# A change to a kernel

A Trainium2 kernel in raw Bass. Each change is traced through the code before it is run; then its result is given, and at the end why.

## The inputs

From the reference program:

~~~python
kernel_name = 'mk_decoder_preln_d2_seqx_r8_4beb38'
~~~

The reference program's inputs, by name, type and shape:

~~~text
x: float32 [4, 256, 256]
ctx_512: float32 [4, 1601, 64]
L0_attn_Wk: float32 [256, 256]
L0_attn_Wv: float32 [256, 256]
L0_attn_Wr: float32 [256, 256]
L0_attn_Wo: float32 [256, 256]
L0_attn_time_decay: float32 [16, 16]
L0_attn_time_first: float32 [16, 16]
L0_xattn_Wq: float32 [2048, 256]
L0_xattn_w_kc_q: float32 [16, 128, 192]
L0_xattn_w_kc_kv: float32 [16, 128, 64]
L0_xattn_W_qr: float32 [16, 192, 64]
L0_xattn_W_kr: float32 [16, 64, 64]
L0_xattn_Wo: float32 [256, 2048]
L0_ffn_gate_weight: float32 [8, 256]
L0_ffn_w1: float32 [8, 256, 256]
L0_ffn_w2: float32 [8, 256, 256]
L1_attn_w_qkv: float32 [3072, 256]
L1_attn_w_o: float32 [256, 2048]
L1_attn_qn_g: float32 [128]
L1_attn_qn_b: float32 [128]
L1_attn_kn_g: float32 [128]
L1_attn_kn_b: float32 [128]
L1_xattn_Wq: float32 [256, 256]
L1_xattn_Wkv_expand: float32 [512, 64]
L1_xattn_Wout: float32 [256, 256]
L1_ffn_router_w: float32 [16, 256]
L1_ffn_router_bias: float32 [16]
L1_ffn_Wu: float32 [16, 256, 128]
L1_ffn_Wg: float32 [16, 256, 128]
L1_ffn_Wd: float32 [16, 128, 256]
L1_ffn_Su: float32 [1, 256, 256]
L1_ffn_Sg: float32 [1, 256, 256]
L1_ffn_Sd: float32 [1, 256, 256]
~~~

## The kernel

This version passes the check below. Parts that the changes do not touch are left out, as marked.

~~~python
from contextlib import ExitStack
import numpy as np
import concourse.bass as bass
from concourse import mybir
P = 128
F32 = mybir.dt.float32
F32R = mybir.dt.float32r
BF16 = mybir.dt.bfloat16
U32 = mybir.dt.uint32
IndirectOffsetOnAxis = bass.IndirectOffsetOnAxis
ALU = mybir.AluOpType
ACT = mybir.ActivationFunctionType
AX = mybir.AxisListType.X
LN_EPS = 1e-5
B, T, C = 4, 256, 256
NT = B * T // P
KC = C // P
HALF = 512
L = 1601
LT = (L + P - 1) // P
LREST = L - (LT - 1) * P
D = 64
H = 16
PAIRS = H // 2
# ... lines 25 to 34 left out
class PsumBanks:
    def __init__(self, psum, filled, emptied):
        self.psum, self.filled_sem, self.emptied_sem = psum, filled, emptied
        self.jobs, self.order, self.count = {}, [], {e: 0 for e in emptied}
        self.taken = {e: 0 for e in emptied}
        self.base, self.first = 0, 0
    def start_at(self, bank):
        self.base, self.first = len(self.order), bank
    def claim(self, key, by):
        assert key not in self.jobs, key
        self.count[by] += 1
        self.jobs[key] = (len(self.order), by, self.count[by], (self.first + len(self.order) - self.base) % 8,
                          self.order[-8] if len(self.order) - self.base >= 8 else None)
        self.order.append(key)
        return self.bank(key)
    def bank(self, key):
        n = self.jobs[key][3]
        return self.psum[:, n * 512:(n + 1) * 512]
    def earlier(self, key):
        return self.jobs[key][4]
    def filled(self, key):
        return self.filled_sem, self.jobs[key][0] + 1
    def emptied(self, key):
        by, n = self.jobs[key][1:3]
        return self.emptied_sem[by], n
    def take(self, key, by):
        self.taken[by] += 1
        assert self.jobs[key][1:3] == (by, self.taken[by]), (key, self.jobs[key], self.taken)
        return self.bank(key)
def decoder(nc, x, ctx_512, L0_attn_Wk, L0_attn_Wv, L0_attn_Wr, L0_attn_Wo, L0_attn_time_decay, L0_attn_time_first,
# ... lines 65 to 69 left out
    with ExitStack() as ctx:
# ... lines 71 to 76 left out
        ident = sb("ident", [P, P])
# ... lines 78 to 92 left out
        PS = ctx.enter_context(nc.psum_tensor("PS", [P, 8 * 512], F32))
# ... lines 94 to 109 left out
        DUP = at("DUP", 192768, [P, LT, 2 * D])
# ... lines 111 to 132 left out
        KH = [at("KH0", 65536, [P, L + 1], F32R), at("KH1", 78400, [P, L + 1], F32R)]
        KL = [at("KL0", 71968, [P, L + 1], F32R), at("KL1", 145152, [P, L + 1], F32R)]
# ... lines 135 to 254 left out
        filled = sem("bank_filled")
        emptied = {"act": sem("bank_emptied_by_act"), "dve": sem("bank_emptied_by_dve"),
                   "act_turned": sem("turned_bank_emptied_by_act"),
                   "dve_shared": sem("shared_bank_emptied_by_dve")}
        banks = PsumBanks(PS, filled, emptied)
# ... lines 260 to 269 left out
        q_moved = [sem("query_low_parts_moved_even"), sem("query_low_parts_moved_odd")]
# ... lines 271 to 280 left out
        w1_split = sem("folded_query_weights_split")
# ... lines 282 to 303 left out
        phase_ended = sem("phase_ended")
# ... lines 305 to 321 left out
        q_high = sem("query_high_parts")
        dup_ready = sem("kv_duplicated")
        kt_full = sem("keys_turned")
        kh_ready = sem("key_high_parts")
        kl_ready = sem("key_low_parts")
        rows_set = sem("key_pads_set")
# ... lines 328 to 334 left out
        qm_ready = sem("maximum_rows_ready")
# ... lines 336 to 338 left out
        ctx_read = sem("context_moved_out")
        acc_step = sem("weights_added_by_pool")
        sum_full = sem("weight_sums_filled")
        norm_done = sem("context_normalised")
# ... lines 343 to 358 left out
        UNITS = B * PAIRS
# ... lines 360 to 362 left out
        FRONT, BACK = range(0, 6), range(6, LT)
        CTX_BANK = PS[:, 7 * 512:8 * 512]
        def keys_due(u):
            b, p = divmod(u, PAIRS)
            return (b + 1, p // 2) if p % 2 == 0 and b < B - 1 else None
        AHEAD = 4
# ... lines 369 to 375 stand in the diff
            ST_ITEMS += [("block", LT * u + lt) for lt in BACK]
            ST_ITEMS += [("maxima", u + 1)] if u + 1 < UNITS else []
            ST_ITEMS += [("keys", *keys_due(u))] if keys_due(u) else []
            ST_ITEMS += [("sums", u - 1)] if u else []
        ST_ITEMS += [("sums", UNITS - 1)]
        ST_AT = {item: n for n, item in enumerate(ST_ITEMS)}
# ... lines 382 to 384 left out
        def plain_banks(n):
# ... lines 386 to 392 stand in the diff
        NEXT0 = [range(GROUP0[e] + 1 if e else 0, GROUP0[min(e + 1, E0 - 1)] + 1) for e in range(E0)]
# ... lines 394 to 401 left out
        def ended(eng, n):
            eng.drain().then_inc(phase_ended, 1)
            eng.wait_ge(phase_ended, 4 * n)
        @block.tensor
        def _(pe):
            def begin(key, by):
                ps = banks.claim(key, by)
                if banks.earlier(key) is not None:
                    pe.wait_ge(*banks.emptied(banks.earlier(key)))
                return ps
            def mm(o, a, b, start=True, stop=True, **kw):
                return nc.tensor.matmul(o, a, b, start=start, stop=stop, **kw)
            def turn(key, by, parts):
                ps = begin(key, by)
                c = 0
                for a in parts:
                    r, w = a.shape
                    last = nc.tensor.transpose(ps[0:w, c:c + r], a, ident[0:r, 0:r])
# ... lines 420 to 497 left out
            for p in range(PAIRS):
                ps = begin(("w2", p), "act")
                for c, (whole, rest) in enumerate(((0, P), (QW // 2, 32))):
                    o = 256 * c
                    nc.tensor.transpose(ps[:, o:o + P], W2E[:, p, whole:whole + P], ident[:, :])
                    for s in range(2):
                        rows = slice(s * D, (s + 1) * D)
                        last = mm(ps[rows, o + P + s * D:o + P + (s + 1) * D], W2E[rows, p, rest:rest + D], ident[rows, rows])
                last.then_inc(filled, 1)
            turn_x(1)
            ended(pe, 1)
            def z_jobs(n):
                p, half = n // 2, n % 2
                pe.wait_ge(w1_split, p + 1)
                for j in range(3):
                    ps = begin(("z", p, half, j), "dve")
# ... lines 514 to 516 left out
            def q_job(n):
                p, half, s = n // 2, n % 2, n % 2
                pe.wait_ge(*banks.emptied(("z", p, half, 2)))
                ps = begin(("q", p, half), "dve")
                for c, r in enumerate((zc, zs)):
                    mm(ps[0:64, :], W2[:, p, c, 0:64], r[:, s, 0, :], c == 0, False, skip_group_check=True)
                    mm(ps[64:128, :], W2[:, p, c, 64:128], r[:, s, 1, :], c == 0, False, skip_group_check=True)
# ... lines 524 to 536 stand in the diff
                    pe.wait_ge(*st_freed(n - 3))
                return st_bank(*item)
            def keys(b, q):
                pe.wait_ge(dup_ready, 2 * (b + 1))
                ps = st_begin("keys", b, q)
                for i, lt in enumerate(range(4 * q, min(4 * q + 4, LT))):
                    w = P if lt < LT - 1 else LREST
                    last = nc.tensor.transpose(ps[:, i * P:i * P + w], DUP[0:w, lt, :], ident[0:w, 0:w])
                last.then_inc(kt_full, 1)
            def plain_scores(n):
# ... lines 547 to 559 stand in the diff
                              KH[b % 2][h * D:(h + 1) * D, k0:k0 + HALF])
# ... lines 561 to 569 stand in the diff
                        last = mm(ps[:, a:a + 66], QALL[:, p, b, h, st * P:(st + 1) * P], KH[b % 2][:, 3 * HALF:3 * HALF + 66])
                last.then_inc(tail_full, 1)
            def turn_maxima(u):
                pe.wait_ge(mx_ready, u + 1)
                ps = st_begin("maxima", u)
                nc.tensor.transpose(ps[0:4, 0:P], nm[u % 2][:, :], ident[:, :]).then_inc(mt_full, 1)
            def turned_scores(u, blocks):
                b, p = divmod(u, PAIRS)
                if blocks is FRONT:
                    pe.wait_ge(qh_moved[u % 2], 32 * (u // 2 + 1))
                    pe.wait_ge(qm_ready, u + 1)
                for lt in blocks:
                    w = P if lt < LT - 1 else LREST + 1
                    ps = st_begin("block", LT * u + lt)[0:w, :]
                    mm(ps, KH[b % 2][:, lt * P:lt * P + w], QALL[:, p, b, :, :], True, False)
                    mm(ps, KL[b % 2][0:68, lt * P:lt * P + w], QM[u % 2][0:68, :], False, True).then_inc(st_full, 1)
            def context(u, blocks):
                b = u // PAIRS
                if u >= 1:
                    pe.wait_ge(ctx_read, u)
                for lt in blocks:
                    c, j = divmod(lt, 2)
                    w = P if lt < LT - 1 else LREST
                    pe.wait_ge(p_ready, LT * u + lt + 1)
                    for h in range(2):
                        last = mm(CTX_BANK[h * D:(h + 1) * D, 0:T], KVR[0:w, b, lt, :],
                                  PW[c][0:w, j * HALF + h * T:j * HALF + (h + 1) * T], lt == 0, lt == LT - 1)
                    if j == 1 or lt == LT - 1:
                        last.then_inc(ctx_part, 1)
            def weight_sums(u):
                pe.wait_ge(acc_step, ADDS * (u + 1))
                ps = st_begin("sums", u)
# ... lines 602 to 609 stand in the diff
            turn_maxima(0)
            for n in range(PLAINS, PLAINS + AHEAD):
                plain_scores(n)
            for u in range(UNITS):
                middle, late, after = plains_after(u)
                turned_scores(u, FRONT)
                if u + 1 < UNITS:
# ... lines 617 to 622 left out
                if u + 1 < UNITS:
                    turn_maxima(u + 1)
                if keys_due(u):
                    keys(*keys_due(u))
                if u >= 1:
                    weight_sums(u - 1)
                context(u, range(LT))
                for n in after:
                    plain_scores(n)
            pe.drain().then_inc(phase_ended, 1)
            banks.start_at(3)
            def attended(t):
                if t == 0:
                    pe.wait_ge(nat_read, PLAINS * UNITS)
                if t == 4:
                    pe.wait_ge(ctx_read, UNITS)
                pe.wait_ge(norm_done, PAIRS * (t // 2 + 1))
                out_product(("xo", t), [(CTX[:, p, t * P:(t + 1) * P], U[:, p, :]) for p in range(PAIRS)])
            def turn_half(g):
                pe.wait_ge(hn_ready, NT * 2 + 4 * (g + 1))
                for kc in range(KC):
                    turn(("ht", 2, g, kc), "act" if g or kc else "dve",
                         [HN[2][:, 4 * g + i, kc * P:(kc + 1) * P] for i in range(4)])
            def logits0(g):
                for kc in range(KC):
                    pe.wait_ge(*banks.emptied(("ht", 2, g, kc)))
                ps = begin(("logits0", g), "dve")
# ... lines 650 to 654 left out
            def rank0():
                pe.wait_ge(mask_ready, NT - 1)
                ps = begin("rank0", "dve")
# ... lines 658 to 663 left out
            def up0(e):
# ... lines 665 to 667 left out
                ps = begin(("u0", e), "act")
# ... lines 669 to 673 left out
            def down0(e):
                pe.wait_ge(*banks.emptied(("u0", e)))
                ps = begin(("d0", e), "dve")
# ... lines 677 to 688 left out
            weight_sums(UNITS - 1)
# ... lines 690 to 707 left out
            for e in range(E0 + 1):
# ... lines 709 to 711 left out
                    up0(e)
# ... lines 713 to 719 stand in the diff
                for kc in range(KC):
# ... lines 721 to 725 left out
            for n in range(6 * NT):
                qkv(n)
                t, g = n // 6, n % 6
                if g < 5 and 5 * t + g >= 4:
# ... lines 730 to 736 stand in the diff
                        score(k, units[k])
# ... lines 738 to 752 left out
            def a_score(n, unit):
                b, g, st = unit
                tok = slice((2 * b + st) * P, (2 * b + st + 1) * P)
                nk = P * (st + 1)
                for i in range(st + 1):
                    ps = begin(("a", "s", n, i), "act")
# ... lines 759 to 765 left out
            def a_use(n, unit):
                b, g, st = unit
                ps = begin(("a", "o", n), "dve")
# ... lines 769 to 771 left out
            def latents():
# ... lines 773 to 777 left out
                for ct in range(KC):
                    for g in range(2):
                        pe.wait_ge(*banks.emptied(("ylat", g)))
                        ps = begin(("yk", ct, g), "act")
                        mm(ps, y_kvT[:, ct * P:(ct + 1) * P], y_latT[:, 2 * g:2 * g + 2, :]).then_inc(filled, 1)
                for b in range(B):
                    ps = begin(("yv", b), "act")
# ... lines 785 to 789 left out
            for t in range(NT):
                if t == 4:
                    latents()
                if t % 2 == 0:
# ... lines 794 to 800 stand in the diff
            def y_score(n, unit):
                b, ct, hg, st = unit
                tok = slice((2 * b + st) * P, (2 * b + st + 1) * P)
# ... lines 804 to 806 left out
                both = [begin(("y", "s", n, i), "act") for i in range(2)]
                for ps in both:
                    mask(ps, st, 2)
                for i, ps in enumerate(both):
                    rows = slice(32 * (2 * hg + i), 32 * (2 * hg + i + 1))
# ... lines 812 to 814 left out
            def y_use(n, unit):
                b, ct, hg, st = unit
                ps = begin(("y", "o", n), "dve")
# ... lines 818 to 879 left out
            def tile_down(j):
                pe.wait_ge(*banks.emptied(("eh", j)))
                ps = begin(("ey", j), "act")
# ... lines 883 to 910 left out
                    tile_down(j - 2)
# ... lines 912 to 918 stand in the diff
            def link(ins):
                steps[0] += 1
                ins.then_inc(act_step, 1)
                act.wait_ge(act_step, steps[0])
            def copy_out(key, dst, src=None):
                ps = banks.take(key, "act")
                act.wait_ge(*banks.filled(key))
                nc.scalar.activation(dst, src(ps) if src else ps, ACT.Copy).then_inc(emptied["act"], 1)
# ... lines 927 to 957 left out
            for ct in range(KC):
                for half in range(2):
                    cols = slice(half * HALF, (half + 1) * HALF)
# ... lines 961 to 963 left out
                    nc.scalar.activation(first, first, ACT.Copy, scale=r_tf[:, ct:ct + 1]).then_inc(w_exp, 1)
                if ct == 0:
                    guarded(0)
            for ct in range(KC):
                for half in range(2):
                    cols = slice(half * HALF, (half + 1) * HALF)
                    ps = banks.take(("kvr", 2, ct, half), "act")
                    act.wait_ge(*banks.filled(("kvr", 2, ct, half)))
                    nc.scalar.activation(r_sig[:, ct, cols], ps, ACT.Sigmoid).then_inc(emptied["act"], 1)
# ... lines 973 to 982 left out
            for g in range(4):
                ps = banks.take(("w2t", g), "act")
                act.wait_ge(*banks.filled(("w2t", g)))
                src = ps[:, 0:2 * QW].rearrange("p (i q) -> p i q", i=2)
                nc.scalar.activation(W2E[:, 2 * g:2 * g + 2, 0:QW], src, ACT.Copy)
                nc.scalar.activation(W2E[:, 2 * g:2 * g + 2, QW:QW + 32], src[:, :, 0:32], ACT.Copy).then_inc(emptied["act"], 1)
            for g in range(4):
                copy_out(("u", g), U[:, 2 * g:2 * g + 2, :])
            def folded(pairs):
                for p in pairs:
                    ps = banks.take(("w2", p), "act")
                    act.wait_ge(*banks.filled(("w2", p)))
                    src = ps.rearrange("p (c w) -> p c w", c=2)
                    nc.scalar.activation(W2[:, p, :, 0:P], src[:, :, 0:P], ACT.Copy)
                    nc.scalar.activation(W2[0:D, p, :, P:P + D], src[0:D, :, P:P + D], ACT.Copy)
                    nc.scalar.activation(W2[D:P, p, :, P + D:256], src[D:P, :, P + D:256], ACT.Copy).then_inc(emptied["act"], 1)
# ... lines 999 to 1002 left out
            folded(range(4, PAIRS))
            for g in range(2):
                for kc in range(KC):
                    act.wait_ge(*banks.filled(("ht", 1, g, kc)))
                    nc.scalar.activation(z_HTh[:, g, kc, :], banks.bank(("ht", 1, g, kc)), ACT.Copy).then_inc(x_high1, 1)
# ... lines 1008 to 1021 stand in the diff
                for lt in blocks:
                    c, j = divmod(lt, 2)
# ... lines 1024 to 1026 left out
                    rows = P if c < 6 else LREST
                    act.wait_ge(st_full, LT * u + lt + 1)
                    nc.scalar.activation(PW[c][0:rows, j * HALF:(j + 1) * HALF], st_bank("block", LT * u + lt)[0:rows, :],
                                         ACT.Exp).then_inc(p_ready, 1)
            def context_out(u):
# ... lines 1032 to 1039 stand in the diff
                if keys_due(u):
                    keys(*keys_due(u))
                context_out(u)
            act.drain().then_inc(phase_ended, 1)
# ... lines 1044 to 1060 left out
            for e in range(E0):
# ... lines 1062 to 1064 left out
                ps = banks.take(("u0", e), "act")
# ... lines 1066 to 1068 left out
                nc.scalar.activation(f_hT[:, e % 2, :], ps[:, 0:KC * CAP0], ACT.Gelu).then_inc(emptied["act"], 1)
# ... lines 1070 to 1076 stand in the diff
            def scaled(n):
                act.wait_ge(hinv_ready, n + 1)
                act.wait_ge(m_sum, n + 1)
                for h in range(4):
                    m1 = a_m1[:, n % 6, h * P:(h + 1) * P]
                    ins = nc.scalar.activation(m1, m1, ACT.Copy, scale=a_ss[:, n % 4, h:h + 1])
                ins.then_inc(m_scaled, 1)
            for n in range(5 * NT + 4):
                if n < 5 * NT:
# ... lines 1086 to 1089 left out
                    nc.scalar.activation(a_sq[:, n % 2, :], banks.bank(key), ACT.Square).then_inc(sq_ready, 1)
# ... lines 1091 to 1096 left out
                if n % 5 == 0 and n >= 5 and n <= 5 * NT:
# ... lines 1098 to 1104 stand in the diff
                        m = k - 3
# ... lines 1106 to 1108 left out
                        ps = banks.take(key, "act_turned")
                        act.wait_ge(*banks.filled(key))
                        nc.scalar.activation(s_pt[:, m % 2, 0, :], ps, ACT.Copy).then_inc(emptied["act_turned"], 1)
                    if k < len(units):
# ... lines 1113 to 1118 left out
                        for i in range(4 // per):
                            ps = banks.take((tag, "s", k, i), "act")
# ... lines 1121 to 1135 left out
            act.wait_ge(v_cleared, 1)
# ... lines 1137 to 1143 stand in the diff
            softmax_units("y", Y_UNITS, len(A_UNITS), 0.25)
# ... lines 1145 to 1152 left out
            for n in range(4):
                ps = banks.take(("su", n), "act")
                act.wait_ge(*banks.filled(("su", n)))
                nc.scalar.activation(e_su[:, n, :], ps, ACT.Silu).then_inc(emptied["act"], 1)
            def gate(j):
# ... lines 1158 to 1160 left out
                nc.scalar.activation(e_st[:, j % 2, :], banks.bank(("eu", j))[:, 0:P], ACT.Silu).then_inc(tile_silu, 1)
# ... lines 1162 to 1169 left out
            for j in range(TILES1 + 2):
# ... lines 1171 to 1174 left out
                if 0 <= j - 2:
# ... lines 1176 to 1182 stand in the diff
            def link(ins):
                steps[0] += 1
                ins.then_inc(dve_step, 1)
                dve.wait_ge(dve_step, steps[0])
            V = nc.vector
            def copy_out(key, dst, src=None):
                ps = banks.take(key, "dve")
                dve.wait_ge(*banks.filled(key))
                V.tensor_copy(dst, src(ps) if src else ps).then_inc(emptied["dve"], 1)
            def normalise(k, g, before=None):
# ... lines 1193 to 1205 left out
                for t in tiles:
                    V.tensor_scalar(HN[k][:, t, :], X[:, t, :], mv[:, t, 0:1], rstd[:, t:t + 1],
                                    ALU.subtract, ALU.mult).then_inc(hn_ready, 1)
# ... lines 1209 to 1224 left out
            def weighted(ct, half):
                cols = slice(half * HALF, (half + 1) * HALF)
# ... lines 1227 to 1229 left out
                V.tensor_tensor(r_wv[:, ct, cols], r_w[:, ct, cols], ps, ALU.mult).then_inc(emptied["dve"], 1)
# ... lines 1231 to 1234 left out
            for ct in range(KC):
                for half in range(2):
                    cols = slice(half * HALF, (half + 1) * HALF)
# ... lines 1238 to 1241 left out
                    V.tensor_scalar(r_w[:, ct, cols], ps, -10.0, 10.0, ALU.max, ALU.min).then_inc(emptied["dve"], 1)
# ... lines 1243 to 1254 left out
            for g in range(2):
                for kc in range(KC):
                    ps = banks.take(("ht", 1, g, kc), "dve")
                    dve.wait_ge(x_high1, KC * g + kc + 1)
                    dve.wait_ge(*banks.filled(("ht", 1, g, KC - 1)))
                    V.tensor_tensor(z_HTl[:, g, kc, :], ps, z_HTh[:, g, kc, :].bitcast(F32), ALU.subtract).then_inc(emptied["dve"], 1)
            ended(dve, 1)
            dve.wait_ge(rope_loaded, 32)
            def rotate(n):
                p, half, s = n // 2, n % 2, n % 2
                for j in range(3):
                    key = ("z", p, half, j)
                    ps = banks.take(key, "dve")
# ... lines 1268 to 1272 left out
            def lows(n):
                p, half, s = n // 2, n % 2, n % 2
                ps = banks.take(("q", p, half), "dve")
                dve.wait_ge(q_high, 2 * (n + 1))
                if n >= 2:
                    dve.wait_ge(q_moved[s], 32 * (n // 2))
                for i in range(2):
                    rows = slice(i * D, (i + 1) * D)
                    hi = QALL[rows, p, 2 * half:2 * half + 2, i, :].bitcast(F32)
                    ins = V.tensor_tensor(qlo[s][rows, :].rearrange("p (b t) -> p b t", b=2),
                                          ps[rows, :].rearrange("p (b t) -> p b t", b=2), hi, ALU.subtract)
                ins.then_inc(emptied["dve"], 1)
            rotate(0)
# ... lines 1286 to 1293 stand in the diff
                cols = slice(q * HALF, q * HALF + w)
                V.tensor_tensor(KL[b % 2][0:D, cols], st_bank("keys", b, q)[0:D, 0:w], KH[b % 2][0:D, cols].bitcast(F32),
                                ALU.subtract).then_inc(kl_ready, 1)
            def maxima(n):
# ... lines 1298 to 1303 left out
            def tail_maxima(u):
# ... lines 1305 to 1307 left out
                src = st_bank("tail", u).rearrange("p (h s c) -> p h s c", h=2, s=2)[:, :, :, 0:LREST]
# ... lines 1309 to 1316 left out
            def maximum_rows(u):
                dve.wait_ge(mt_full, u + 1)
                if u >= 2:
                    dve.wait_ge(st_full, LT * (u - 1))
                V.tensor_tensor(QM[u % 2][64:68, :].rearrange("p (j t) -> p j t", j=4),
                                st_bank("maxima", u)[0:4, 0:P].unsqueeze(1).to_broadcast([4, 4, P]),
                                ident[0:4, 0:4].unsqueeze(2).to_broadcast([4, 4, P]), ALU.mult).then_inc(qm_ready, 1)
            def normalised(u):
                b, p = divmod(u, PAIRS)
# ... lines 1326 to 1328 left out
                dve.wait_ge(inv_ready, u + 1)
# ... lines 1330 to 1337 stand in the diff
            all_maxima(0)
            maximum_rows(0)
            for n in range(PLAINS, PLAINS + AHEAD):
                maxima(n)
            for u in range(UNITS):
                middle, late, after = plains_after(u)
                if u + 1 < UNITS:
                    tail_maxima(u + 1)
                for n in middle:
                    maxima(n)
                if u + 1 < UNITS:
                    all_maxima(u + 1)
                for n in late:
                    maxima(n)
                if u + 1 < UNITS:
                    maximum_rows(u + 1)
                if keys_due(u):
                    keys(*keys_due(u))
                if u >= 1:
                    normalised(u - 1)
                for n in after:
                    maxima(n)
            dve.drain().then_inc(phase_ended, 1)
            def attended(t):
                if t == 2:
                    normalised(UNITS - 1)
# ... lines 1364 to 1387 left out
            V.tensor_tensor(f_b[:, :, 0:E0], f_l[:, :, 0:E0], bcast(f_mx[:, 0, :], E0), ALU.subtract).then_inc(e_shift, 1)
# ... lines 1389 to 1412 left out
            def centre(kc):
                for g in range(5):
                    dve.wait_ge(*banks.emptied(("awT", kc, g)))
                for h in (0, 10):
# ... lines 1417 to 1420 left out
                    link(V.tensor_tensor(qk, qk, mu.unsqueeze(2).to_broadcast([P, 10, P]), ALU.subtract))
# ... lines 1422 to 1430 left out
            for e in range(E0 + 1):
# ... lines 1432 to 1434 left out
                if e >= 1:
                    ps = banks.take(("d0", e - 1), "dve")
# ... lines 1437 to 1439 left out
                    V.tensor_copy(f_y[:, (e - 1) % 3, :], ps[0:CAP0 // 2, :]).then_inc(emptied["dve"], 1)
# ... lines 1441 to 1447 stand in the diff
                return a_m1[:, n % 6, :].rearrange("p (h d) -> p h d", h=4)
            def parts(n):
                i, s = n % 5 // 4, n // 5 % 2
                key = ("qkv", n // 5, n % 5)
                ps = banks.take(key, "dve")
# ... lines 1453 to 1470 left out
                    V.reciprocal(a_ss[:, (n - 1) % 4, :], a_ss[:, (n - 1) % 4, :]).then_inc(hinv_ready, 1)
# ... lines 1472 to 1478 stand in the diff
                        per, nk = heads_in_bank(tag, units[k]), P * (units[k][-1] + 1)
                        for i in range(4 // per):
                            key = (tag, "s", k, i)
                            dve.wait_ge(*banks.filled(key))
                            ins = V.tensor_reduce(s_mx[:, k % 3, i * per:(i + 1) * per],
                                                  banks.bank(key)[:, 0:per * nk].rearrange("p (h k) -> p h k", h=per), AX, ALU.max)
# ... lines 1485 to 1497 left out
            def a_after(n, unit):
                b, g, st = unit
# ... lines 1500 to 1506 stand in the diff
# ... lines 1507 to 1511 left out
            def hidden(n):
                half, it = divmod(n, 2)
                ps = banks.take(("sg", n), "dve_shared")
# ... lines 1515 to 1518 left out
            logits = [half_of(banks.take(("logits1", half), "dve_shared")[:, 0:NT * E1].rearrange("p (t e) -> p t e", t=NT), half)
# ... lines 1520 to 1524 left out
            first_choice(slice(0, NT), E1, f_b, e_oh[:, 0, :, :], 1)
            link(V.scalar_tensor_tensor(f_b[:, :, :], e_oh[:, 0, :, :], NEG, f_b[:, :, :], ALU.mult, ALU.add))
            first_choice(slice(0, NT), E1, f_b, e_oh[:, 1, :, :], 1)
# ... lines 1528 to 1531 left out
            for half in range(2):
                V.tensor_tensor(half_of(f_e, half), logits[half], bcast(half_of(f_mx[:, 0, :], half), E1),
                                ALU.subtract).then_inc(emptied["dve_shared"], 1)
            hidden(0)
            ps = banks.take("rank1", "dve")
# ... lines 1537 to 1578 left out
            def gated_tile(j):
                ps = banks.take(("eu", j), "dve")
# ... lines 1581 to 1597 left out
            for t in range(NT):
                dve.wait_ge(*banks.emptied(("sd", t)))
                dve.wait_ge(both_back[t], 32)
# ... lines 1601 to 1607 stand in the diff
            steps = [0]
            def link(ins):
                steps[0] += 1
                ins.then_inc(pool_step, 1)
                pool.wait_ge(pool_step, steps[0])
# ... lines 1613 to 1615 left out
            G.memset(KVR[:, :, LT - 1, :], 0.0).then_inc(kv_cleared, 1)
# ... lines 1617 to 1621 left out
            pool.drain().then_inc(decay_set, 1)
# ... lines 1623 to 1629 left out
            def split(p):
                wide, narrow = slice(0, 2 * P), slice(2 * P, 3 * P)
                src = W1[:, :, 3 * P * p:3 * P * (p + 1)].rearrange("p k (h q) -> p k h q", h=2)
                high, low = ([w[:, :, cols].rearrange("p k (h q) -> p k h q", h=2) for cols in (wide, narrow)] for w in z_w[p])
# ... lines 1634 to 1636 left out
                for i in range(2):
                    ins = G.tensor_tensor(low[i], parts[i], high[i].bitcast(F32), ALU.subtract)
                ins.then_inc(w1_split, 1)
            pool.wait_ge(*banks.emptied(("w1", H - 1)))
            split(0)
            ended(pool, 1)
# ... lines 1643 to 1648 left out
            def doubled(b):
                for s in range(2):
                    G.tensor_copy(DUP[:, :, s * D:(s + 1) * D], KVR[:, b, :, :]).then_inc(dup_ready, 1)
            pool.wait_ge(kv_loaded, 16 * (2 * B + 2))
            for p in range(1, PAIRS):
                if p == PAIRS - 1:
                    pool.wait_ge(*banks.filled(("z", 0, 1, 2)))
                split(p)
# ... lines 1657 to 1668 stand in the diff
                    if i > 0:
# ... lines 1670 to 1678 left out
                pool.wait_ge(p_ready, LT * (u + 1))
                G.tensor_tensor(WS[u % 2][0:LREST, :], WS[u % 2][0:LREST, :], PW[6][0:LREST, :], ALU.add).then_inc(acc_step, 1)
            for u in range(UNITS):
# ... lines 1682 to 1688 stand in the diff
            pool.wait_ge(*banks.emptied(("xo", NT - 1)))
            def head_tables(i, s):
# ... lines 1691 to 1699 left out
                pool.drain().then_inc(tables_ready, 1)
# ... lines 1701 to 1703 left out
            pool.drain().then_inc(slots_cleared, 1)
# ... lines 1705 to 1714 left out
                pool.wait_ge(res_sent[i], 16 * len(range(i, E0, 3)))
# ... lines 1716 to 1722 stand in the diff
            def biased(n):
# ... lines 1724 to 1727 left out
            for n in range(5 * NT + 2):
                if n < 5 * NT:
# ... lines 1730 to 1736 stand in the diff
                pool.wait_ge(si_ready, base_n + n + 1)
# ... lines 1738 to 1747 left out
            for n, unit in enumerate(A_UNITS):
# ... lines 1749 to 1755 stand in the diff
            link(G.memset(y_wop[:, :, :, :], 0.0))
# ... lines 1757 to 1765 left out
                pool.wait_ge(tile_sent[i], 16 * len(range(i, TILES1, 4)))
# ... lines 1767 to 1773 stand in the diff
            ov = out.rearrange("b (t p) c -> (b t) p c", p=P)
            sp.dma_start(ident[:, :], ident_c).then_inc(consts_loaded, 16)
# ... lines 1776 to 1801 left out
            for b in range(B):
                whole = (LT - 1) * P
                sp.dma_start(KVR[:, b, 0:LT - 1, :], ctx_512[b, 0:whole, :].rearrange("(t p) d -> p t d", p=P)).then_inc(kv_loaded, 16)
                sp.dma_start(KVR[0:LREST, b, LT - 1, :], ctx_512[b, whole:L, :]).then_inc(kv_loaded, 16)
            for n in range(2 * PAIRS):
                p, half, s = n // 2, n % 2, n % 2
                sp.wait_ge(*banks.emptied(("q", p, half)))
                for i in range(2):
                    o = slice((1 - i) * D, (2 - i) * D)
                    sp.dma_start(QALL[o, p, 2 * half:2 * half + 2, i, :].bitcast(F32),
# ... lines 1812 to 1818 stand in the diff
                    sp.wait_ge(st_full, LT * (u - 1))
# ... lines 1820 to 1826 stand in the diff
            sp.dma_start(f_w1[:, :, :, :], L0_ffn_w1.rearrange("e (k p) i -> p e k i", p=P)).then_inc(moe0_loaded, 16)
# ... lines 1828 to 1833 left out
            for i, a in enumerate((L1_attn_qn_g, L1_attn_qn_b, L1_attn_kn_g, L1_attn_kn_b)):
# ... lines 1835 to 1841 left out
            for e in range(E0):
# ... lines 1843 to 1849 stand in the diff
            sp.dma_start(y_wo[:, :, :], L1_xattn_Wout.rearrange("(o p) i -> p o i", p=P)).then_inc(lat_loaded, 16)
            sp.dma_start(y_wkv[:, :, :], L1_xattn_Wkv_expand.rearrange("(o p) i -> p o i", p=P)).then_inc(lat_loaded, 16)
# ... lines 1852 to 1858 stand in the diff
            sp.dma_start(m_wd[:, E1:E1X, :], L1_ffn_Sd[0].rearrange("(s i) c -> i s c", i=P)).then_inc(moe1_loaded, 16)
            def up_weights(a, z):
                for i, w in enumerate((L1_ffn_Wu, L1_ffn_Wg)):
# ... lines 1862 to 1870 left out
            for i, w in enumerate((L1_ffn_Su, L1_ffn_Sg)):
# ... lines 1872 to 1944 left out
~~~

## The check

Each version is built for the chip and then run in the instruction-level simulator with its race detector on. The run must end, and the outputs must be finite and agree with the reference within bounds. A version can fail by a data race, a semaphore race, a deadlock, NaN or inf, wrong values, a read of memory that it has not written, or a refusal by the build. The simulator fills memory that was never written with NaN and refuses most reads of bytes that still belong to an earlier tile.

## Change 1, to the kernel above

~~~diff
--- before.py
+++ after.py
@@ -369,7 +369,7 @@
         def plains_after(u):
             return [[n for n in range(PLAINS * (u + 1) + a, PLAINS * (u + 1) + z) if n < PLAINS * UNITS]
                     for a, z in ((4, 6), (6, 8), (8, 10))]
-        ST_ITEMS = [("keys", 0, q) for q in range(4)] + [("tail", 0), ("maxima", 0)]
+        ST_ITEMS = [("tail", 0), ("maxima", 0)]
         for u in range(UNITS):
             ST_ITEMS += [("block", LT * u + lt) for lt in FRONT]
             ST_ITEMS += [("tail", u + 1)] if u + 1 < UNITS else []
@@ -386,7 +386,7 @@
             return PS[:, (3 + 2 * (n % 2)) * 512:(5 + 2 * (n % 2)) * 512]
         def st_freed(n):
             kind, *at_ = ST_ITEMS[n]
-            return {"keys": lambda: (kl_ready, 4 * at_[0] + at_[1] + 1), "maxima": lambda: (qm_ready, at_[0] + 1),
+            return {"keys": lambda: (kl_ready, 4 * (at_[0] - 1) + at_[1] + 1), "maxima": lambda: (qm_ready, at_[0] + 1),
                     "block": lambda: (p_ready, at_[0] + 1), "tail": lambda: (tail_read, at_[0] + 1),
                     "sums": lambda: (norm_done, at_[0] + 1)}[kind]()
         GROUP0 = [((e + 1) * CAP0 - 1) // (2 * P) for e in range(E0)]
@@ -524,13 +524,24 @@
                 for c, r in enumerate((zc, zs)):
                     last = mm(ps, W2[:, p, c, 128:256], r[:, s, 2, :], False, c == 1, skip_group_check=True)
                 last.then_inc(filled, 1)
+            def first_keys():
+                pe.wait_ge(dup_ready, 2)
+                for q in range(4):
+                    ps = begin(("k", q), "dve")
+                    for i, lt in enumerate(range(4 * q, min(4 * q + 4, LT))):
+                        w = P if lt < LT - 1 else LREST
+                        last = nc.tensor.transpose(ps[:, i * P:i * P + w], DUP[0:w, lt, :], ident[0:w, 0:w])
+                    last.then_inc(filled, 1)
             wait_ht(1)
+            banks.start_at(len(banks.order) % 8 + 4)
             z_jobs(0)
             for n in range(2 * PAIRS):
                 if n + 1 < 2 * PAIRS:
                     z_jobs(n + 1)
+                if n == 2 * PAIRS - 2:
+                    first_keys()
                 q_job(n)
-            ended(pe, 2)
+            assert banks.jobs[("q", PAIRS - 1, 1)][3] == 7
             def st_begin(*item):
                 n = ST_AT[item]
                 if n >= 3:
@@ -547,13 +558,14 @@
                 u, i = divmod(n, PLAINS)
                 b, p = divmod(u, PAIRS)
                 if n == 0:
-                    pe.wait_ge(rows_set, 1)
-                    for s in range(2):
-                        pe.wait_ge(q_moved[s], 32 * PAIRS)
+                    pe.wait_ge(q_high, 2 * (2 * PAIRS - 1))
+                    pe.wait_ge(*banks.emptied(("k", 2)))
+                if n == 1:
+                    pe.wait_ge(*banks.emptied(("q", PAIRS - 1, 0)))
                 if n >= 2:
                     pe.wait_ge(nat_read, n - 1)
-                if p == 0:
-                    pe.wait_ge(kl_ready, 4 * b + i % 3 + 1)
+                if p == 0 and b > 0:
+                    pe.wait_ge(kl_ready, 4 * (b - 1) + i % 3 + 1)
                 for h in range(2):
                     st, k0 = i // 3, i % 3 * HALF
                     last = mm(plain_banks(n)[:, h * 512:(h + 1) * 512], QALL[h * D:(h + 1) * D, p, b, h, st * P:(st + 1) * P],
@@ -561,9 +573,15 @@
                 last.then_inc(nat_full, 1)
             def plain_tail(u):
                 b, p = divmod(u, PAIRS)
+                if u == 0:
+                    pe.wait_ge(*banks.emptied(("q", PAIRS - 1, 1)))
+                    pe.wait_ge(rows_set, 1)
+                    for s in range(2):
+                        pe.wait_ge(q_moved[s], 32 * PAIRS)
                 ps = st_begin("tail", u)
-                if p == 0:
-                    pe.wait_ge(kl_ready, 4 * b + 4)
+                if p == 0 and b > 0:
+                    pe.wait_ge(rows_set, 2)
+                    pe.wait_ge(kl_ready, 4 * b)
                 for h in range(2):
                     for st in range(2):
                         a = h * 256 + st * P
@@ -602,8 +620,6 @@
                 for h in range(2):
                     last = mm(ps[h * D:(h + 1) * D, 0:T], ones[:, 0:D], WS[u % 2][:, h * T:(h + 1) * T])
                 last.then_inc(sum_full, 1)
-            for q in range(4):
-                keys(0, q)
             for n in range(PLAINS):
                 plain_scores(n)
             plain_tail(0)
@@ -713,7 +729,7 @@
                 if e >= 1:
                     down0(e - 1)
             turn_x(3)
-            ended(pe, 4)
+            ended(pe, 3)
             def qkv(n):
                 t, g = n // 6, n % 6
                 ps = begin(("qkv", t, g), "dve" if g < 5 else "act")
@@ -730,7 +746,7 @@
                     qk_turn(5 * t + g - 4)
             for n in range(5 * NT - 4, 5 * NT):
                 qk_turn(n)
-            ended(pe, 5)
+            ended(pe, 4)
             def softmax_units(tag, units, turnable, score, use):
                 for k in range(len(units) + 4):
                     if k < len(units):
@@ -794,7 +810,7 @@
                     pe.wait_ge(*banks.emptied(("a", "o", 4 * (t + 2) - 1)))
                 out_product(("ao", t), [(QKT[:, h, t * P:(t + 1) * P], a_woT[:, h, :]) for h in range(H)])
             turn_x(4)
-            ended(pe, 6)
+            ended(pe, 5)
             for ct in range(KC):
                 for half in range(2):
                     chan_product(4, ("yq", ct, half), "act", lambda kc: y_wqT[:, kc, ct * P:(ct + 1) * P], half)
@@ -912,7 +928,7 @@
             pe.wait_ge(*banks.emptied(("sg", 3)))
             for t in range(4, NT):
                 shared_down(t)
-            ended(pe, 7)
+            ended(pe, 6)
         @block.scalar
         def _(act):
             steps = [0]
@@ -1008,14 +1024,18 @@
             ended(act, 1)
             for n in range(2 * PAIRS):
                 p, half = n // 2, n % 2
+                if n == 2 * PAIRS - 2:
+                    for q in range(4):
+                        act.wait_ge(*banks.filled(("k", q)))
+                        w = min(HALF, L - q * HALF)
+                        nc.scalar.activation(KH[0][:, q * HALF:q * HALF + w], banks.bank(("k", q))[:, 0:w], ACT.Copy).then_inc(kh_ready, 1)
                 act.wait_ge(*banks.filled(("q", p, half)))
                 for s in range(2):
                     rows = slice(s * D, (s + 1) * D)
                     src = banks.bank(("q", p, half))[rows, :].rearrange("p (b t) -> p b t", b=2)
                     nc.scalar.activation(QALL[rows, p, 2 * half:2 * half + 2, s, :], src, ACT.Copy).then_inc(q_high, 1)
-            ended(act, 2)
             def keys(b, q):
-                act.wait_ge(kt_full, 4 * b + q + 1)
+                act.wait_ge(kt_full, 4 * (b - 1) + q + 1)
                 w = min(HALF, L - q * HALF)
                 nc.scalar.activation(KH[b % 2][:, q * HALF:q * HALF + w], st_bank("keys", b, q)[:, 0:w], ACT.Copy).then_inc(kh_ready, 1)
             def weights(u, blocks):
@@ -1032,8 +1052,6 @@
                 b, p = divmod(u, PAIRS)
                 act.wait_ge(ctx_part, CHUNKS * (u + 1))
                 nc.scalar.activation(CTX[:, p, b * T:(b + 1) * T], CTX_BANK[:, 0:T], ACT.Copy).then_inc(ctx_read, 1)
-            for q in range(4):
-                keys(0, q)
             for u in range(UNITS):
                 weights(u, FRONT)
                 weights(u, BACK)
@@ -1070,7 +1088,7 @@
             for g in range(2):
                 deviations(3, g)
             ht_out(3)
-            ended(act, 4)
+            ended(act, 3)
             def qk_out(n):
                 t, g = n // 5, n % 5
                 copy_out(("qkT", n), QKT[:, 4 * g:4 * g + 4, t * P:(t + 1) * P])
@@ -1098,7 +1116,7 @@
                     copy_out(("qkv", n // 5 - 1, 5), a_v[:, n // 5 - 1, :])
                 if n >= 4:
                     qk_out(n - 4)
-            ended(act, 5)
+            ended(act, 4)
             def softmax_units(tag, units, base_n, scale):
                 for k in range(len(units) + 3):
                     if k >= 3:
@@ -1137,7 +1155,7 @@
             for b in range(B):
                 copy_out(("yv", b), y_v[:, b, :, :, 0:16], lambda ps: ps.rearrange("p (k h d) -> p k h d", k=2, h=H))
             turned_norm(4)
-            ended(act, 6)
+            ended(act, 5)
             for ct in range(KC):
                 for half in range(2):
                     copy_out(("yq", ct, half), y_q[:, ct, half * HALF:(half + 1) * HALF])
@@ -1176,7 +1194,7 @@
                     result_out(j - 2)
             act.wait_ge(*banks.emptied(("logits1", 1)))
             nc.scalar.activation(f_e[:, :, :], f_e[:, :, :], ACT.Exp).then_inc(e_exp, 1)
-            ended(act, 7)
+            ended(act, 6)
         @block.vector
         def _(dve):
             steps = [0]
@@ -1286,8 +1304,15 @@
             for n in range(2 * PAIRS):
                 if n + 1 < 2 * PAIRS:
                     rotate(n + 1)
+                if n == 2 * PAIRS - 2:
+                    for q in range(4):
+                        ps = banks.take(("k", q), "dve")
+                        dve.wait_ge(kh_ready, q + 1)
+                        w = min(HALF, L - q * HALF)
+                        cols = slice(q * HALF, q * HALF + w)
+                        V.tensor_tensor(KL[0][0:D, cols], ps[0:D, 0:w], KH[0][0:D, cols].bitcast(F32),
+                                        ALU.subtract).then_inc(emptied["dve"], 1)
                 lows(n)
-            ended(dve, 2)
             def keys(b, q):
                 dve.wait_ge(kh_ready, 4 * b + q + 1)
                 w = min(HALF, L - q * HALF)
@@ -1330,8 +1355,6 @@
                 dve.wait_ge(ctx_read, u + 1)
                 out_ = CTX[:, p, b * T:(b + 1) * T]
                 V.tensor_tensor(out_, out_, sums, ALU.mult).then_inc(norm_done, 1)
-            for q in range(4):
-                keys(0, q)
             for n in range(PLAINS):
                 maxima(n)
             tail_maxima(0)
@@ -1441,7 +1464,7 @@
             normalise(3, 0, result)
             normalise(3, 1, result)
             ht_out(3)
-            ended(dve, 4)
+            ended(dve, 3)
             def table(a):
                 return a.unsqueeze(1).to_broadcast([P, 4, a.shape[1]])
             def m1_of(n):
@@ -1472,7 +1495,7 @@
             dve.wait_ge(masks_loaded, 16)
             V.tensor_copy(s_maskb[:, :], s_mask[:, :])
             V.tensor_copy(s_identb[:, :], ident[:, :]).then_inc(mask_set, 1)
-            ended(dve, 5)
+            ended(dve, 4)
             def softmax_units(tag, units, base_n, scale, after):
                 for k in range(len(units) + 4):
                     if k < len(units):
@@ -1500,7 +1523,7 @@
                 copy_out(("a", "o", n), QKT[:, 4 * g:4 * g + 4, (2 * b + st) * P:(2 * b + st + 1) * P])
             softmax_units("a", A_UNITS, 0, float(P) ** -0.5, a_after)
             turned_norm(4, added("ao"))
-            ended(dve, 6)
+            ended(dve, 5)
             def y_after(n, unit):
                 b, ct, hg, st = unit
                 copy_out(("y", "o", n), y_ax[ct][:, hg, (2 * b + st) * P:(2 * b + st + 1) * P], lambda ps: ps[:, 0:P])
@@ -1601,7 +1624,7 @@
                 V.scalar_tensor_tensor(X[:, t, :], e_yg[:, t, 0, :], e_w[:, 0, t:t + 1], X[:, t, :], ALU.mult, ALU.add).then_inc(both_added, 1)
                 dve.wait_ge(both_added, t + 1)
                 V.scalar_tensor_tensor(X[:, t, :], e_yg[:, t, 1, :], e_w[:, 1, t:t + 1], X[:, t, :], ALU.mult, ALU.add).then_inc(x_final, 1)
-            ended(dve, 7)
+            ended(dve, 6)
         @block.gpsimd
         def _(pool):
             G = nc.gpsimd
@@ -1657,12 +1680,16 @@
                 if p in (2, 3, 4, 5):
                     roped(p - 2)
             doubled(0)
-            ended(pool, 2)
-            for k in (*KH, *KL):
-                link(G.memset(k[:, L:L + 1].bitcast(F32), 0.0))
-            for k in KL:
-                link(G.memset(k[64:68, :].bitcast(F32), 1.0))
-            pool.drain().then_inc(rows_set, 1)
+            pool.wait_ge(w1_split, PAIRS)
+            def pads_set(i):
+                for k in (KH[i], KL[i]):
+                    link(G.memset(k[:, L:L + 1].bitcast(F32), 0.0))
+                G.memset(KL[i][64:68, :].bitcast(F32), 1.0).then_inc(rows_set, 1)
+            pads_set(0)
+            pool.wait_ge(rows_set, 1)
+            pool.wait_ge(*banks.emptied(("q", PAIRS - 1, 1)))
+            pads_set(1)
+            pool.wait_ge(rows_set, 2)
             def added_up(u):
                 for i in range(5):
                     pool.wait_ge(p_ready, LT * u + 2 * i + 4)
@@ -1682,7 +1709,7 @@
                 b, p = divmod(u, PAIRS)
                 n = (u + 1) // PAIRS + 1 if u else 1
                 if (u == 0 or p == PAIRS - 1) and n < B:
-                    pool.wait_ge(kt_full, 4 * n)
+                    pool.wait_ge(*((kt_full, 4 * (n - 1)) if n > 1 else banks.filled(("k", 3))))
                     doubled(n)
                 added_up(u)
             pool.drain().then_inc(phase_ended, 1)
@@ -1716,7 +1743,7 @@
             for t in range(NT):
                 G.indirect_dma_start(f_yg[:, t, :], None, ys0, IndirectOffsetOnAxis(ap=f_idx[:, t:t + 1], axis=0),
                                      bounds_check=last_slot, oob_is_err=False).then_inc(res_back[t], 16)
-            ended(pool, 4)
+            ended(pool, 3)
             def rotated(n):
                 pool.wait_ge(m_part, n + 1)
                 G.tensor_tensor(a_m1[:, n % 6, :], a_m1[:, n % 6, :], a_m2[:, n % 2, :], ALU.add).then_inc(m_sum, 1)
@@ -1730,7 +1757,7 @@
                     rotated(n)
                 if n >= 2:
                     biased(n - 2)
-            ended(pool, 5)
+            ended(pool, 4)
             G.memset(y_v[:, :, :, :, :], 0.0).then_inc(v_cleared, 1)
             def over_sums(n, unit, base_n):
                 nk = P * (unit[-1] + 1)
@@ -1749,7 +1776,7 @@
                 over_sums(n, unit, 0)
             pool.wait_ge(lat_loaded, 16 * (4 + B))
             masked_keys(0)
-            ended(pool, 6)
+            ended(pool, 5)
             masked_keys(1)
             for n, unit in enumerate(Y_UNITS):
                 over_sums(n, unit, len(A_UNITS))
@@ -1767,7 +1794,7 @@
             for t in range(NT):
                 for k in range(2):
                     G.indirect_dma_start(e_yg[:, t, k, :], None, ys1, IndirectOffsetOnAxis(ap=e_idx[:, k * NT + t:k * NT + t + 1], axis=0)).then_inc(both_back[t], 16)
-            ended(pool, 7)
+            ended(pool, 6)
         @block.sync
         def _(sp):
             xv = x.rearrange("b (t p) c -> (b t) p c", p=P)
@@ -1812,7 +1839,7 @@
                                  qlo[s][i * D:(i + 1) * D, :].bitcast(F32).rearrange("p (b t) -> p b t", b=2)).then_inc(q_moved[s], 16)
             for s in range(2):
                 sp.wait_ge(q_moved[s], 32 * PAIRS)
-            sp.wait_ge(phase_ended, 4 * 2)
+            sp.wait_ge(*banks.emptied(("q", PAIRS - 1, 1)))
             for u in range(UNITS):
                 b, p = divmod(u, PAIRS)
                 if u >= 2:
@@ -1820,7 +1847,7 @@
                 for h in range(2):
                     sp.dma_start(QM[u % 2][0:D, h * T:(h + 1) * T].bitcast(F32),
                                  QALL[h * D:(h + 1) * D, p, b, h, :].bitcast(F32)).then_inc(qh_moved[u % 2], 16)
-            sp.wait_ge(phase_ended, 4 * 3)
+            sp.wait_ge(phase_ended, 4 * 2)
             sp.dma_start(g_nat[:, :], L0_ffn_gate_weight).then_inc(moe0_loaded, 16)
             sp.dma_start(f_rev[:, :, :], rev_c).then_inc(moe0_loaded, 16)
             sp.dma_start(f_tri[:, :], tri_c[:, 0:P]).then_inc(moe0_loaded, 16)
@@ -1843,7 +1870,7 @@
                 sp.wait_ge(*banks.emptied(("d0", e)))
                 sp.dma_start(ys0[e * CAP0:(e + 1) * CAP0, :].rearrange("(i p) c -> p i c", i=2),
                              f_y[:, e % 3, :].rearrange("p (i c) -> p i c", i=2)).then_inc(res_sent[e % 3], 16)
-            sp.wait_ge(phase_ended, 4 * 4)
+            sp.wait_ge(phase_ended, 4 * 3)
             sp.dma_start(s_mask[:, :], mask_c).then_inc(masks_loaded, 16)
             sp.wait_ge(*banks.filled(("a", "o", len(A_UNITS) - 1)))
             sp.dma_start(y_wq[:, :, :], L1_xattn_Wq.rearrange("(o p) i -> p o i", p=P)).then_inc(lat_loaded, 16)
@@ -1852,7 +1879,7 @@
             for b in range(B):
                 sp.dma_start(y_lat[:, 2 * b:2 * b + 2, :], ctx_512[b, 0:T, :].rearrange("(t p) d -> p t d", p=P)).then_inc(lat_loaded, 16)
             sp.dma_start(y_hm[:, :], hmask_c).then_inc(lat_loaded, 16)
-            sp.wait_ge(phase_ended, 4 * 6)
+            sp.wait_ge(phase_ended, 4 * 5)
             sp.dma_start(m_rw[:, :], L1_ffn_router_w).then_inc(router_loaded, 16)
             sp.dma_start(m_rb[:, :], L1_ffn_router_bias.partition_broadcast(P)).then_inc(moe1_loaded, 16)
             sp.dma_start(m_wd[:, 0:E1, :], L1_ffn_Wd.rearrange("e i c -> i e c")).then_inc(moe1_loaded, 16)
~~~

### Trace

1. Hunks in order.
 - `ST_ITEMS` drops the four `("keys", 0, q)` items; `st_freed` for keys counts `kl_ready` from b = 1.
 - PE: `first_keys` puts k0..k3 in the rotating banks. `banks.start_at(len % 8 + 4)` is new, and `ended(pe, 2)` becomes an assert on bank 7.
 - `plain_scores` and `plain_tail` get new waits; `keys(0, q)` is removed.
 - ACT: KH[0] copies at n = 14; `kt_full` shifted by 4; `ended(act, 2)` removed.
 - DVE: KL[0] at n = 14; `ended(dve, 2)` removed.
 - Pool: `pads_set(0)` and `pads_set(1)` with `rows_set` 1 and 2; the `doubled` wait is changed.
 - SP: the wait on phase 2 becomes a wait on the last q. All later phase numbers drop by one.

2. Phase numbers. The printed increments per engine are now ended 1, the attention drain 2, then ended 3, 4, 5, 6. SP waits 4*2, 4*3 and 4*5 where it had 4*3, 4*4 and 4*6. The four engines PE, ACT, DVE and Pool each add one. The printed counts agree.

3. New bank rotation. `earlier` is None for the first eight claims after `start_at`. Are the old contents still being read? `ended(pe, 1)` waits `phase_ended` 4. DVE's last ht reads and ACT's `folded` copies precede their own drains, so every bank is free.

4. The order after `start_at` is z0, then per n z(n+1) and q(n), with the four k between z15 and q14. That is 48 + 16 + 4 = 68 claims. The last has index 67 and bank (len%8 + 4 + 67) % 8 = (len%8 + 7) % 8. The assert holds if len%8 is 0. The earlier claims are partly left out, so this total cannot be formed. Taking it as 0: q12 = 2, z14 = 3, 4, 5, q13 = 6, z15 = 7, 0, 1, k0..k3 = 2, 3, 4, 5, q14 = 6, q15 = 7.

5. `take` order on DVE at n = 14: rotate(15), k0..k3, lows(14). The claim order is z15, k, q14. They match, and `filled` rises once per k in claim order.

6. Deadlock at n = 14? PE's k0 waits emptied(q12), done by lows(12); k1..k3 wait z14, done by rotate(14). ACT handles q13, then the keys, then q14. DVE waits `kh_ready` q+1, which needs only `filled`. `dup_ready` 2 comes from `doubled(0)`, after `split(7)`, whose only printed PE dependency is z(0,1,2). There is no cycle.

7. First plain scores. n = 0 writes banks 3 and 4; `banks.emptied(("k", 2))` covers the DVE reads of k1 and k2, and through `kh_ready` the ACT reads. KH[0] columns 0..1535 are then complete. n = 1 writes banks 5 and 6; emptied(q14) covers k3 and q14. QALL uses only rows h for head h, which are the high parts; the DMA fills the other rows. `plain_tail(0)` waits emptied(q15), `rows_set` 1 and both `q_moved`, so the pad column and low halves exist. CTX_BANK, bank 7, follows emptied(q15).

8. Counts for b = 1. PE makes `kt_full` 1..4 and ACT waits 4*0+q+1. `kh_ready` already holds 4 from the first keys, and DVE waits 4*1+q+1. `kl_ready` goes 1..4; the tail waits 4*b = 4. `doubled(1)` waits filled(k3), so the DUP reads are done; `doubled(2)` at u = 7 waits `kt_full` 4. At b = 3 the tail waits 12, the last `kl_ready` value. These agree.

9. Pads. KH[0] is written by ACT in columns 0..1600 and by Pool in column 1601; KL[0] rows 0..63 by DVE and rows 64..67 by Pool. These are disjoint. KL column L is ordered before the rows 64..67 by `link`. Overlap with earlier buffers at 65536..78376 rests on left-out placement lines. What can be shown: PE's z15 waits `w1_split` 8 before any k, so ACT and DVE writes follow all splits. For KH[1] and KL[1], emptied(q15) implies PE, ACT and DVE are finished with phase 2. SP's QM transfers start from that same point.

10. The three st banks at the end. Removing four items is not a multiple of three, so every st item changes bank. The count is now 2 + 32*13 blocks + 31 tails + 31 maxima + 12 keys + 32 sums = 524. The tail of the list is block 12 of u = 31 at n = 521, sums(30) at 522, sums(31) at 523. Banks, taking the printed rule of reuse after three and the base in which the next phase starts at bank 3, are n % 3: 2, 0, 1. Before, with 528 items, they were 0, 1, 2 for n = 525, 526, 527.

11. Does the next phase allow that? `banks.start_at(3)` gives eight claims with no `emptied` wait: banks 3, 4, 5, 6, 7, 0, 1, 2. xo5 then falls in bank 0. Lines 690 to 707, which call them, are left out.

12. xo6 and xo7 wait `norm_done` 8*4 = 32, which frees both sums. xo5 waits only 8*(5//2+1) = 24, plus the earlier `ctx_read` 32. Formerly bank 0 last held a block, whose Exp precedes `ctx_read` 32 on ACT. Now bank 0 holds sums(30), freed by `norm_done` 31 according to `st_freed`.

13. Is `normalised(30)` ordered before xo5 some other way? The st wait that would free n = 522 belongs to n = 525, which does not exist. sums(31) at n = 523 waits n = 520, a block. `qm_ready` 32 and `nat_read` 192 are incremented by DVE no later than the u = 30 iteration, before `normalised(30)` in u = 31. `ctx_read` comes from ACT, which has no printed wait on `norm_done`. `acc_step` comes from Pool off `p_ready`. No printed wait closes it.

14. On time, two short DVE operations probably finish before context(31) and xo0..xo4, so values would usually be right. The ordering is nevertheless missing. The Trainium skill's page on PSUM says a TensorE write and another engine's access in one bank and quadrant need a semaphore, since the hardware does not arbitrate.

15. Weighing. The key counts, the new banks and the first-key handoff close. The remaining fault is PE writing xo5 into bank 0 while DVE may still use sums(30), because the four removed items rotated the st banks under an unchanged `start_at(3)`. A left-out wait between xo4 and xo5, or other claims there, would undo it; the bank assert and buffer placement are also unseen. The forecast is a data race on PSUM.

Verdict before the run: it fails with a data race (chance of passing: 35 in 100).

### Result

The version failed with a data race.

~~~text
PsumBankConflict: PSUM bank conflict (core 0): PE WRITE(PS) and the earlier DVE READ(PS) both use PSUM bank 0, partitions 0-31, and nothing orders them: the earlier instruction is DVE instruction #575 and engine PE is only synchronized with DVE instructions through #573.
Prior Instruction I-12870 : DVE TensorTensor wait:S[context_moved_out]>=31 out=[dt.float32@CTX_123_set+6912:[[8192, 128], [1, 256]]] in=[dt.float32@CTX_123_set+6912:[[8192, 128], [1, 256]], dt.float32@PS_set:[[4096, 128], [1, 256]]] op=AluOpType.mult  update:S[context_normalised]++1
Current Instruction I-4807 :  PE Matmult wait:S[context_normalised]>=24 out=[dt.float32@PS_set:[[4096, 128], [1, 256]]] in=[dt.float32@U_66_set:[[2048, 128], [1, 256]], dt.float32@CTX_123_set+640:[[8192, 128], [1, 128]]] start_tensor_calc=True stop_tensor_calc=False tile_size=(128, 128) tile_position=(0, 0) 
~~~

## Trying a fix

Step 12 found this fault. The DVE TensorTensor that waits `context_moved_out` 31 is `normalised(30)`, reading sums(30) in bank 0. The PE Matmult reading CTX at 640, tile 5, is xo5; its `context_normalised` wait of 24 stops short, and the repair must supply 31 at that first reuse.

~~~diff
--- before.py
+++ after.py
@@ -653,4 +653,6 @@
                 if t == 4:
                     pe.wait_ge(ctx_read, UNITS)
+                if t == 5:
+                    pe.wait_ge(norm_done, UNITS - 1)
                 pe.wait_ge(norm_done, PAIRS * (t // 2 + 1))
                 out_product(("xo", t), [(CTX[:, p, t * P:(t + 1) * P], U[:, p, :]) for p in range(PAIRS)])
~~~

The thirty-first `norm_done` increment is that of `normalised(30)`, so xo5 then follows the last read of bank 0. DVE issues it in its loop, before its own `attended` work, so no cycle arises. Bank 2, a block, is covered by `ctx_read` 32. No count or bank changes. The remaining risk is a second fault in left-out later code that the stop concealed. Chance of passing: 88 in 100.

The patched version passed the check.

The run confirms that the wait for 31 closes the reported pair and that no second fault stops the check; it was not run on a chip. The patch cures the fault, giving up only the freedom of xo5 to overtake `normalised(30)`; the change stays whole. What first claims banks 1 and 2 after sums(31) and the block rests on left-out claims.

## Why change 1 failed

The deciding rule comes from the Trainium skill's PSUM page: two engines on one bank and quadrant need a semaphore, as hardware does not arbitrate. In the passing kernel bank 0 last held a block, whose Exp precedes `ctx_read` 32 on ACT, and `attended(4)` waits for that. An overlap on a chip would raise a collision or spoil the sums; whether timing allows one was not run.

The trace in hindsight. Steps 10, 12 and 13 decided it, and they hold. Step 4 left the assert open; the program was built and ran, so bank 7 holds and `len(banks.order) % 8` was 0. Step 10's rotation of three rested on the left-out `st_bank`, and step 11's claim order on left-out calls; bank 0 in the message confirms both for this pair. Step 9's buffer placement also rested on left-out lines, and the patched version's pass raises no conflict there. Step 14's timing is a guess, not run.

To carry over. When items are added to, removed from or moved in a list whose index picks a rotating PSUM bank, recompute the banks of the last items and check each unguarded first claim of the next phase against the last accesses of its bank by other engines.
